# Last-batch scheduling: splitting the final key–value products on the Pool queue and spreading the early expert-tile plan across the Vector engine's last attention steps

A Trainium2 kernel in raw Bass, reviewed for correctness before it was run.

## The reference

~~~python
import numpy as np
import jax
import jax.numpy as jnp
def _softmax(x, axis=-1):
    return jax.nn.softmax(x, axis=axis)
def _gelu(x):
    return jax.nn.gelu(x, approximate=True)
def _silu(x):
    return jax.nn.silu(x)
def _sigmoid(x):
    return jax.nn.sigmoid(x)
def _layernorm(x, axis=-1, eps=1e-05):
    m = jnp.mean(x, axis=axis, keepdims=True)
    v = jnp.var(x, axis=axis, keepdims=True)
    return (x - m) / jnp.sqrt(v + eps)
def _scatter_add(tgt, idx, src, axis=0):
    return tgt.at[idx].add(src)
def _segment_sum(src, seg, n):
    return jax.ops.segment_sum(src, seg, n)
kernel_name = 'mk_decoder_preln_d1_seqx_r8_5bb291'
def setup_inputs(seed: int=0):
    np.random.seed(seed)
    _w = jnp.asarray
    def _rec_inputs():
        import jax
        import jax.numpy as jnp
        _rk = jax.random.key(seed)
        x = -0.0002928 + 1 * jax.random.normal(jax.random.fold_in(_rk, 1), (8, 256, 128), jnp.float32)
        _lenS = 256 - jax.random.randint(jax.random.fold_in(_rk, 7), (8,), 0, max(1, 256 // 4) + 1, jnp.int32)
        _lenS2 = 256 - jax.random.randint(jax.random.fold_in(_rk, 8), (8,), 0, max(1, 256 // 4) + 1, jnp.int32)
        _ctx_1024P = jax.random.normal(jax.random.fold_in(_rk, 11), (8, 16, 128), jnp.float32)
        _ctx_1024c = jax.random.dirichlet(jax.random.fold_in(_rk, 511), 0.3 * jnp.ones((16,), jnp.float32), (8, 256))
        _ctx_1024t = jnp.einsum('bsk,bkd->bsd', _ctx_1024c, _ctx_1024P)
        _ctx_1024t = _ctx_1024t * jax.lax.rsqrt(jnp.mean(jnp.square(_ctx_1024t)) + 1e-12) * 0.953939
        ctx_1024 = -1.39393e-06 + 0.999914 * (_ctx_1024t + 0.3 * jax.random.normal(jax.random.fold_in(_rk, 611), (8, 256, 128), jnp.float32))
        return (x, ctx_1024)
    x, ctx_1024 = _rec_inputs()
    def _L0_attn_setup():
        import jax, jax.numpy as jnp
        import numpy as np
        DIM = 128
        HEADS = 16
        DIM_HEAD = 64
        DIM_INNER = HEADS * DIM_HEAD
        SCALE = DIM_HEAD ** (-0.5)
        def rmsnorm(x, w):
            eps = jnp.asarray(jnp.finfo(x.dtype).eps, x.dtype)
            var = jnp.mean(jnp.square(x), axis=-1, keepdims=True)
            return x * jax.lax.rsqrt(var + eps) * w
        key = jax.random.key(seed)
        ks = jax.random.split(key, 6)
        tokens = jax.random.normal(ks[0], (2, 256, DIM), dtype=jnp.float32)
        norm_w = jnp.ones((DIM,), dtype=jnp.float32)
        Wq = jax.random.normal(ks[1], (DIM, DIM_INNER), dtype=jnp.float32) * 0.02
        Wkv = jax.random.normal(ks[2], (DIM, 2 * DIM_INNER), dtype=jnp.float32) * 0.02
        Wout = jax.random.normal(ks[3], (DIM_INNER, DIM), dtype=jnp.float32) * 0.02
        Wg = jax.random.normal(ks[4], (DIM, HEADS), dtype=jnp.float32) * 0.02
        return {'tokens': tokens, 'norm_w': norm_w, 'Wq': Wq, 'Wkv': Wkv, 'Wout': Wout, 'Wg': Wg}
    _L0_attn_all = _L0_attn_setup()
    _L0_attn_in = {k: v for k, v in _L0_attn_all.items() if k in ('norm_w', 'Wq', 'Wkv', 'Wout', 'Wg')}
    del _L0_attn_all
    def _L0_xattn_setup():
        import jax, jax.numpy as jnp
        import numpy as np
        import math
        HIDDEN = 128
        HEADS = 16
        HEAD = HIDDEN // HEADS
        SCALE_BASE = 512.0
        def _gammas(heads):
            return 1.0 - jnp.exp(jnp.linspace(math.log(1.0 / 32.0), math.log(1.0 / 512.0), heads))
        def _xpos(x, downscale):
            S, d = (x.shape[2], x.shape[3])
            half = d // 2
            base_scale = (jnp.arange(0, d, 2, dtype=jnp.float32) + 0.4 * d) / (1.4 * d)
            pos = jnp.arange(S, dtype=jnp.float32)
            scale = base_scale[None, :] ** (pos / SCALE_BASE)[:, None]
            if downscale:
                scale = 1.0 / scale
            inv_freq = 1.0 / 10000.0 ** (jnp.arange(half, dtype=jnp.float32) / half)
            sinusoid = pos[:, None] * inv_freq[None, :]
            sin = jnp.repeat(jnp.sin(sinusoid) * scale, 2, axis=-1)
            cos = jnp.repeat(jnp.cos(sinusoid) * scale, 2, axis=-1)
            x1 = x[..., ::2]
            x2 = x[..., 1::2]
            rot = jnp.stack([-x2, x1], axis=-1).reshape(x.shape)
            return x * cos + rot * sin
        def _decay_mask(S, gammas):
            n = jnp.arange(S)[:, None]
            m = jnp.arange(S)[None, :]
            diff = (n - m).astype(jnp.float32)
            mask = n >= m
            pw = jnp.maximum(diff, 0.0)[None, :, :]
            return jnp.where(mask[None, :, :], gammas[:, None, None] ** pw, 0.0)
        def retention_forward(Q, K, V):
            B, S, _ = Q.shape
            def split(x, hd):
                return x.reshape(B, S, HEADS, hd).transpose(0, 2, 1, 3)
            q = _xpos(split(Q, HEAD), downscale=False)
            k = _xpos(split(K, HEAD), downscale=True)
            v = split(V, HEAD)
            D = _decay_mask(S, _gammas(HEADS).astype(Q.dtype))
            scores = jnp.einsum('bhsd,bhtd->bhst', q, k) * D[None]
            out = jnp.einsum('bhst,bhtd->bhsd', scores, v)
            return out.transpose(0, 2, 1, 3).reshape(B, S, HEADS * HEAD)
        key = jax.random.key(seed)
        kq, kk, kv = jax.random.split(key, 3)
        B, S = (2, 256)
        return {'Q': jax.random.normal(kq, (B, S, HIDDEN), dtype=jnp.float32), 'K': jax.random.normal(kk, (B, S, HIDDEN), dtype=jnp.float32), 'V': jax.random.normal(kv, (B, S, HIDDEN), dtype=jnp.float32)}
    _L0_xattn_all = _L0_xattn_setup()
    _L0_xattn_in = {k: v for k, v in _L0_xattn_all.items() if k in ()}
    del _L0_xattn_all
    def _L0_ffn_setup():
        import jax, jax.numpy as jnp
        import numpy as np
        D = 128
        H = 512
        E = 12
        K = 3
        B, S = (1, 256)
        key = jax.random.key(seed)
        ks = jax.random.split(key, 6)
        scale = 0.02
        x = jax.random.normal(ks[0], (B, S, D), dtype=jnp.float32)
        Wg = jax.random.normal(ks[1], (D, E), dtype=jnp.float32) * scale
        Wup = jax.random.normal(ks[2], (E, D, H), dtype=jnp.float32) * scale
        bup = jax.random.normal(ks[3], (E, H), dtype=jnp.float32) * scale
        Wdown = jax.random.normal(ks[4], (E, H, D), dtype=jnp.float32) * scale
        bdown = jax.random.normal(ks[5], (E, D), dtype=jnp.float32) * scale
        return {'x': x, 'Wg': Wg, 'Wup': Wup, 'bup': bup, 'Wdown': Wdown, 'bdown': bdown}
    _L0_ffn_all = _L0_ffn_setup()
    _L0_ffn_in = {k: v for k, v in _L0_ffn_all.items() if k in ('Wg', 'Wup', 'bup', 'Wdown', 'bdown')}
    del _L0_ffn_all
    return {'x': x, 'ctx_1024': ctx_1024, 'L0_attn_norm_w': _L0_attn_in['norm_w'], 'L0_attn_Wq': _L0_attn_in['Wq'], 'L0_attn_Wkv': _L0_attn_in['Wkv'], 'L0_attn_Wout': _L0_attn_in['Wout'], 'L0_attn_Wg': _L0_attn_in['Wg'], 'L0_ffn_Wg': _L0_ffn_in['Wg'], 'L0_ffn_Wup': _L0_ffn_in['Wup'], 'L0_ffn_bup': _L0_ffn_in['bup'], 'L0_ffn_Wdown': _L0_ffn_in['Wdown'], 'L0_ffn_bdown': _L0_ffn_in['bdown']}
def reference(x, ctx_1024, L0_attn_norm_w, L0_attn_Wq, L0_attn_Wkv, L0_attn_Wout, L0_attn_Wg, L0_ffn_Wg, L0_ffn_Wup, L0_ffn_bup, L0_ffn_Wdown, L0_ffn_bdown):
    import jax
    import jax.numpy as jnp
    def _L0_attn_ref(tokens, norm_w, Wq, Wkv, Wout, Wg):
        import jax, jax.numpy as jnp
        import numpy as np
        DIM = 128
        HEADS = 16
        DIM_HEAD = 64
        DIM_INNER = HEADS * DIM_HEAD
        SCALE = DIM_HEAD ** (-0.5)
        def rmsnorm(x, w):
            eps = jnp.asarray(jnp.finfo(x.dtype).eps, x.dtype)
            var = jnp.mean(jnp.square(x), axis=-1, keepdims=True)
            return x * jax.lax.rsqrt(var + eps) * w
        b, n, _ = tokens.shape
        x = rmsnorm(tokens, norm_w)
        q = x @ Wq
        kv = x @ Wkv
        k, v = jnp.split(kv, 2, axis=-1)
        def split_heads(t):
            return t.reshape(b, n, HEADS, DIM_HEAD).transpose(0, 2, 1, 3)
        q, k, v = map(split_heads, (q, k, v))
        sim = jnp.einsum('bhid,bhjd->bhij', q, k) * SCALE
        causal_mask = jnp.triu(jnp.ones((n, n), dtype=bool), k=1)
        sim = jnp.where(causal_mask, jnp.asarray(-jnp.finfo(sim.dtype).max, sim.dtype), sim)
        attn = jax.nn.softmax(sim, axis=-1)
        out = jnp.einsum('bhij,bhjd->bhid', attn, v)
        gates = jax.nn.sigmoid(x @ Wg)
        gates = gates.transpose(0, 2, 1)[..., None]
        out = gates * out
        out = out.transpose(0, 2, 1, 3).reshape(b, n, DIM_INNER)
        return out @ Wout
    def _L0_xattn_ref(Q, K, V):
        import jax, jax.numpy as jnp
        import numpy as np
        import math
        HIDDEN = 128
        HEADS = 16
        HEAD = HIDDEN // HEADS
        SCALE_BASE = 512.0
        def _gammas(heads):
            return 1.0 - jnp.exp(jnp.linspace(math.log(1.0 / 32.0), math.log(1.0 / 512.0), heads))
        def _xpos(x, downscale):
            S, d = (x.shape[2], x.shape[3])
            half = d // 2
            base_scale = (jnp.arange(0, d, 2, dtype=jnp.float32) + 0.4 * d) / (1.4 * d)
            pos = jnp.arange(S, dtype=jnp.float32)
            scale = base_scale[None, :] ** (pos / SCALE_BASE)[:, None]
            if downscale:
                scale = 1.0 / scale
            inv_freq = 1.0 / 10000.0 ** (jnp.arange(half, dtype=jnp.float32) / half)
            sinusoid = pos[:, None] * inv_freq[None, :]
            sin = jnp.repeat(jnp.sin(sinusoid) * scale, 2, axis=-1)
            cos = jnp.repeat(jnp.cos(sinusoid) * scale, 2, axis=-1)
            x1 = x[..., ::2]
            x2 = x[..., 1::2]
            rot = jnp.stack([-x2, x1], axis=-1).reshape(x.shape)
            return x * cos + rot * sin
        def _decay_mask(S, gammas):
            n = jnp.arange(S)[:, None]
            m = jnp.arange(S)[None, :]
            diff = (n - m).astype(jnp.float32)
            mask = n >= m
            pw = jnp.maximum(diff, 0.0)[None, :, :]
            return jnp.where(mask[None, :, :], gammas[:, None, None] ** pw, 0.0)
        def retention_forward(Q, K, V):
            B, S, _ = Q.shape
            def split(x, hd):
                return x.reshape(B, S, HEADS, hd).transpose(0, 2, 1, 3)
            q = _xpos(split(Q, HEAD), downscale=False)
            k = _xpos(split(K, HEAD), downscale=True)
            v = split(V, HEAD)
            D = _decay_mask(S, _gammas(HEADS).astype(Q.dtype))
            scores = jnp.einsum('bhsd,bhtd->bhst', q, k) * D[None]
            out = jnp.einsum('bhst,bhtd->bhsd', scores, v)
            return out.transpose(0, 2, 1, 3).reshape(B, S, HEADS * HEAD)
        return retention_forward(Q, K, V)
    def _L0_ffn_ref(x, Wg, Wup, bup, Wdown, bdown):
        import jax, jax.numpy as jnp
        import numpy as np
        D = 128
        H = 512
        E = 12
        K = 3
        B, S = (1, 256)
        gate_logits = jnp.einsum('bsd,de->bse', x, Wg)
        topw, sel = jax.lax.top_k(gate_logits, K)
        topw = jax.nn.softmax(topw.astype(jnp.float32), axis=-1).astype(x.dtype)
        cw = jnp.einsum('bsk,bske->bse', topw, jax.nn.one_hot(sel, E, dtype=x.dtype))
        h = jax.nn.gelu(jnp.einsum('bsd,edh->ebsh', x, Wup) + bup[:, None, None, :], approximate=False)
        y = jnp.einsum('ebsh,ehd->ebsd', h, Wdown) + bdown[:, None, None, :]
        return jnp.einsum('bse,ebsd->bsd', cw, y)
    x = x + _L0_attn_ref(_layernorm(x, axis=-1), L0_attn_norm_w, L0_attn_Wq, L0_attn_Wkv, L0_attn_Wout, L0_attn_Wg)
    x = x + _L0_xattn_ref(_layernorm(x, axis=-1), ctx_1024, ctx_1024)
    x = x + _L0_ffn_ref(_layernorm(x, axis=-1), L0_ffn_Wg, L0_ffn_Wup, L0_ffn_bup, L0_ffn_Wdown, L0_ffn_bdown)
    return x
_drawn_inputs = setup_inputs
def setup_inputs(seed=0):
    import zlib
    import numpy as np
    out = dict(_drawn_inputs(seed))
    spreads = {'L0_attn_norm_w': (1.0, 0.6)}
    factors = {'L0_attn_Wq': 8.0,
     'L0_attn_Wkv': 8.0,
     'L0_attn_Wout': 8.0,
     'L0_attn_Wg': 8.0,
     'L0_ffn_Wg': 8.0,
     'L0_ffn_Wup': 8.0,
     'L0_ffn_bup': 64.0,
     'L0_ffn_Wdown': 8.0,
     'L0_ffn_bdown': 200.0}
    for name, (base, spread) in spreads.items():
        noise = np.random.default_rng([zlib.crc32(name.encode()), seed]).standard_normal(out[name].shape)
        drawn = base * np.exp(spread * noise) if base else spread * noise
        out[name] = jnp.asarray(drawn.astype(out[name].dtype))
    for name, factor in factors.items():
        out[name] = (out[name] * factor).astype(out[name].dtype)
    return out
~~~

## The kernel before

This version passed the check below.

Parts that the change does not touch are left out, as marked.

~~~python
from contextlib import ExitStack
import numpy as np
import concourse.bass as bass
from concourse import mybir
F32 = mybir.dt.float32
F32R = mybir.dt.float32r
BF16 = mybir.dt.bfloat16
I32 = mybir.dt.int32
ALU = mybir.AluOpType
ACT = mybir.ActivationFunctionType
AX = mybir.AxisListType
P = 128
B, S, D = 8, 256, 128
T = S // P
NT = B * T
H, DH = 16, 64
PAIRS = H // 2
BLOCKS = 3
RH, RD = 16, 8
HALF = RH * RD * RD // 2
E, HID, TOPK = 12, 512, 3
HC = HID // P
N = B * S
SLOTS = 256
HALVES = SLOTS // P
UNITS = (N * TOPK + E * (P - 1)) // P
EARLY = -(-((B - 2) * S * TOPK - E * (SLOTS - 1)) // SLOTS)
SMALL = E - 1
NEXT = -(-((B - 1) * S * TOPK - E * (SLOTS - 1)) // SLOTS)
LATE = -(-(UNITS - HALVES * NEXT - SMALL) // HALVES)
BIG = NEXT + LATE
PLAIN = NEXT
TILES = BIG + SMALL
DEPTH = 6
CAP = N + SLOTS
PAD = 2 * S + SLOTS
ROWS = E * CAP + SLOTS
ROW = D + 2
SKIP = 1 << 20
FOUT = 4
SCALE = DH ** -0.5
NEG = -3.0e38
FOUND = 3.0e38
LN_EPS = 1e-5
RMS_EPS = float(np.finfo(np.float32).eps)
ROOTS = "natural_log_exp_and_others"
GELUS = "gelu_and_others"
INPUT_SHIFT, RESIDUAL_SHIFT = 20, 40
MAX8 = 8
LGW = E + MAX8
def retention_tables():
# ... lines 52 to 59 left out
    sign = np.tile([-1.0, 1.0], half)
# ... lines 61 to 65 left out
    return np.stack(out).reshape(4, T, P, D).transpose(2, 0, 1, 3).astype(np.float32).copy()
def bc(ap, dim, n):
    shape = list(ap.shape)
    return ap.unsqueeze(dim).broadcast_to(shape[:dim] + [n] + shape[dim:])
def decoder(nc, x, ctx, norm_w, wq, wkv, wout, wg, f_wg, f_wup, f_bup, f_wdown, f_bdown, tables, out):
    with ExitStack() as stack:
        def sb(name, shape, dt=F32):
            return stack.enter_context(nc.sbuf_tensor(name, shape, dt))
        def bank(name):
            return stack.enter_context(nc.psum_tensor(name, [P, 512], F32))
        def sem(name):
            return stack.enter_context(nc.semaphore(name))
# ... lines 78 to 203 left out
        with ExitStack() as first:
            def early(name, shape):
                return first.enter_context(nc.sbuf_tensor(name, shape, F32R))
# ... lines 207 to 224 left out
        sc = stack.enter_context(nc.psum_tensor("sc", [P, 3, 512], F32))
# ... lines 226 to 249 left out
        FIRST, OTHERS = slice(0, P), slice(P, H * DH)
        LAST_CHAIN = 3
# ... lines 252 to 282 left out
        xs = nc.dram_tensor("tokens_by_expert", (ROWS, ROW), F32, kind="Internal").ap()
        ys = nc.dram_tensor("results_by_token", (TOPK * N, D), F32, kind="Internal").ap()
# ... lines 285 to 304 left out
        def _(sp):
# ... lines 306 to 310 left out
            sp.dma_start(tab[:, :, :, :], tables).then_inc(ld_tab, 16)
            sp.dma_start(ctx_b[:, :, :], ctx[0].rearrange("(t p) d -> p t d", p=P)).then_inc(ld_ctx, 16)
            sp.dma_start(wout_sb[:, :, :], wout.rearrange("(c p) d -> p c d", p=P)).then_inc(ld_wo, 16)
            sp.dma_start(fwg_sb[:, :], f_wg).then_inc(ld_wo, 16)
# ... lines 315 to 320 left out
            with sp.Fori(0, B - 1) as i:
                sp.wait_ge(p_kv, at((i, 1), T, 0))
                sp.dma_start(ctx_b[:, :, :], ctx_v[bass.ds(i + 1, 1)].rearrange("a p t d -> p (a t) d")).then_inc(ld_ctx, 16)
            def load(n):
                u = n % DEPTH
# ... lines 326 to 340 left out
            with sp.Fori(0, E) as i:
                r = sp.value_load(pad_row[0:1, bass.ds(i, 1)], min_val=0, max_val=E * CAP - PAD)
                sp.dma_start(xs[bass.ds(r, PAD), :].rearrange("(a p) w -> p a w", p=P), padding[:, :, :]).then_inc(padded, 16)
            sp.wait_ge(v_first, 1)
            for n in range(EARLY):
                load(n)
# ... lines 347 to 373 left out
        def _(pool):
# ... lines 375 to 388 left out
            for m in (tri, tri16):
                pool.affine_select(out=m[:, :], in_=m[:, :], compare_op=ALU.is_ge, fill=0.0, base=0,
                                   pattern=[[1, P]], channel_multiplier=-1).then_inc(consts, 1)
            exact = dict(allow_small_or_imprecise_dtypes=True)
            pool.iota(region[:, :], [[CAP, E]], base=0, channel_multiplier=0, **exact).then_inc(tables_ready, 1)
            pool.iota(steps256[:, :], [[SLOTS, N // SLOTS]], base=0, channel_multiplier=0, **exact).then_inc(tables_ready, 1)
            pool.iota(steps128[:, :], [[P, N // P]], base=0, channel_multiplier=0, **exact).then_inc(tables_ready, 1)
            pool.iota(tau[:, :], [[1, LATE]], base=0, channel_multiplier=0, **exact).then_inc(tables_ready, 1)
            pool.iota(result_row[:, :, :], [[P, T], [N, TOPK]], base=0, channel_multiplier=1).then_inc(tables_ready, 1)
            pool.memset(padding[:, :, 0:D], 0.0)
            pool.memset(padding[:, :, D + 1:ROW], 0.0).then_inc(tables_ready, 1)
            pool.iota(padding[:, :, D:D + 1].bitcast(I32), [[0, PAD // P], [0, 1]], base=SKIP, channel_multiplier=0).then_inc(tables_ready, 1)
            pool.affine_select(out=upto[:, :, :], in_=upto[:, :, :], compare_op=ALU.is_ge, fill=0.0, base=0,
                               pattern=[[1, E], [-1, E]], channel_multiplier=0).then_inc(tables_ready, 1)
            pool.wait_ge(tables_ready, 7)
            pool.dma_start(xs[E * CAP:ROWS, :].rearrange("(a p) w -> p a w", p=P), padding[:, 0:SLOTS // P, :]).then_inc(dispatched, 16)
            pool.memset(spare_p[:, :], 0.0).then_inc(p_cell, 1)
            pool.wait_ge(ld_tab, 16)
            pool.wait_ge(v_split, 5)
            LINKS = 3 + 1 + 3
            BASE = 6
            def rotate(b, link0, src, dst, which):
                c, s = tab[:, 2 * which], tab[:, 2 * which + 1]
                def pairs(a):
                    return a.rearrange("p t (n two) -> p t n two", two=2)
                pool.tensor_tensor(kq1[:, :, :], src[:, :, :], c, ALU.mult).then_inc(p_chain, 1)
                for a, o in ((0, 1), (1, 0)):
                    pool.tensor_tensor(pairs(kq2[:, :, :])[:, :, :, a], pairs(src[:, :, :])[:, :, :, o],
                                       pairs(s)[:, :, :, a], ALU.mult).then_inc(p_chain, 1)
                pool.wait_ge(p_chain, at(b, LINKS, BASE + link0 + 3))
                return pool.tensor_tensor(dst[:, :, :], kq1[:, :, :], kq2[:, :, :], ALU.add)
            def keys(b, at_b, link0):
                pool.wait_ge(ld_ctx, at(b, 16, 16))
                rotate(at_b, link0, ctx_b, kt, 1).then_inc(p_chain, 1)
            def outer(b):
                wait(pool, pe_RET, at(b, 4, 0))
                keys(b, b, 0)
                pool.wait_ge(p_chain, at(b, LINKS, BASE + 4))
                for t in range(T):
                    products(t, kv).then_inc(p_kv, 1)
            def products(t, into):
                k = kt[:, t, :].rearrange("p (h d) -> p h d", h=RH)
                v = ctx_b[:, t, :].rearrange("p (h e) -> p h e", h=RH)
                o = into[:, t, :, :].rearrange("p a (h d e) -> p (a h) d e", d=RD, e=RD)
                return pool.tensor_tensor(o, bc(k, 3, RD), bc(v, 2, RD), ALU.mult)
            def retained(b, t):
                for half in range(2):
                    pool.wait_ge(v_ret, at(b, 4, 2 * t + half + 1))
                    n = 2 * (2 * t + half)
                    q4, q2 = sum4[:, :, :], sum2[:, :, :]
                    pr = prod[:, half, :].rearrange("p (n d) -> p n d", d=RD)
                    pool.tensor_tensor(q4, pr[:, :, 0:4], pr[:, :, 4:8], ALU.add).then_inc(p_sum, 1)
                    pool.wait_ge(p_sum, at(b, 8, n + 1))
                    pool.tensor_tensor(q2, q4[:, :, 0:2], q4[:, :, 2:4], ALU.add).then_inc(p_sum, 1)
                    pool.wait_ge(p_sum, at(b, 8, n + 2))
                    pool.tensor_tensor(ret[:, t, half * 64:(half + 1) * 64], q2[:, :, 0], q2[:, :, 1], ALU.add).then_inc(p_ret, 1)
            def queries(b, link0=4):
                if b == B - 2:
                    pool.wait_ge(p_chain, at(b, LINKS, BASE + link0))
                pool.wait_ge(v_xn2, at(b, 1, 1))
                rotate(b, link0, xn2, qt, 0).then_inc(p_q, 1)
            def carry(n):
                return pool.tensor_tensor(spare_p[:, n:n + 1], tri[:, 0:1], tri[:, 0:1], ALU.mult)
            def pack(b):
                pool.wait_ge(v_xn3, at(b, 1, 1))
                wait(pool, dispatched, at(b, 16 * T * TOPK, 16))
                carry(0)
                for t in range(T):
                    ins = pool.tensor_copy(packed[:, t, :, 0:D], bc(xn3[:, t, :], 1, TOPK))
                ins.then_inc(p_pack, 1)
            def send(b, n):
# ... lines 460 to 477 left out
            def first_half(b, cur):
# ... lines 479 to 482 left out
                send(b, 1)
                pool.wait_ge(v_nm, at(cur, PAIRS, 4))
                carry(5)
                send(b, 2)
            def batch(b, older):
                queries(b)
                if older is not None:
                    send(older, 3)
                for t in range(T):
                    retained(b, t)
                    if older is not None:
                        send(older, 4 + t)
                keep(b)
                pack(b)
                outer(after(b))
                first_half(b, after(after(b)))
            outer(0)
            batch(0, None)
            with pool.Fori(0, B - 3) as i:
                batch((i, 1), (i, 0))
            keys(B - 1, B - 2, 4)
            queries(B - 2, 8)
            send(B - 3, 3)
            retained(B - 2, 0)
            send(B - 3, 4)
            retained(B - 2, 1)
            send(B - 3, 5)
            products(0, kv_last).then_inc(p_kv, 1)
            keep(B - 2)
            products(1, kv_last).then_inc(p_kv, 1)
            pack(B - 2)
            def scatter(n):
                u = n % DEPTH
                pool.wait_ge(p_cell, n + 1)
                pool.wait_ge(f_y, n + 1)
                carry(3).then_inc(p_cell, 1)
                for a in range(halves(n)):
                    pool.indirect_dma_start(
                        out=ys, out_offset=bass.IndirectOffsetOnAxis(ap=row_i[:, u, a:a + 1], axis=0),
                        in_=y_sb[:, u, a, :], in_offset=None,
                        bounds_check=TOPK * N - 1, oob_is_err=False).then_inc(scattered[u], 16)
            begin(B - 2)
            for n in range(3):
                send(B - 2, n)
            queries(B - 1)
            send(B - 2, 3)
            retained(B - 1, 0)
            scatter(0)
            send(B - 2, 4)
            keep(B - 1)
            send(B - 2, 5)
# ... lines 534 to 539 left out
        def _(act):
# ... lines 541 to 571 left out
            def probs(b, s):
                act.wait_ge(v_nm, at(b, PAIRS, s + 1))
                w = s % 2
                for h in (1, 0):
# ... lines 576 to 589 left out
            def kv_high(b, t):
                act.wait_ge(p_kv, at(b, T, t + 1))
                act.activation(kv_hi[:, t, :, :], kv[:, t, :, :], ACT.Copy).then_inc(a_kv, 1)
            def step(cur, prev, nxt, s):
                split = cur is not None and prev is not None and s == 2
                if prev is not None and s in (4, 7):
# ... lines 596 to 667 left out
            def up_high(n):
# ... lines 669 to 671 left out
                if n == 0:
                    act.wait_ge(v_first, 1)
                    act.wait_ge(ld_up, 16)
                if n == EARLY:
# ... lines 676 to 717 left out
        def _(pe):
            pe.wait_ge(consts, 1)
            def x_T(b):
# ... lines 721 to 723 left out
                ins.then_inc(pe_XT, 1)
            def split_product(o, lhs, rhs, last):
                for n, (l, m) in enumerate(((0, 0), (0, 1), (1, 0))):
                    ins = pe.matmul(o, lhs[l], rhs[m], start=(n == 0), stop=(last and n == 2), skip_group_check=True)
                return ins
            def qk_of(b, s, nxt):
                if s == 0:
                    pe.wait_ge(v_xlo, at(b, 1, 1))
                if s == 1:
                    pe.wait_ge(a_xT, at(b, 1, 1))
                if nxt is not None and s == 5:
                    pe.wait_ge(a_xN, at(nxt, 1, 1))
                if b == 0 and s < 2:
                    pe.wait_ge(v_split, 2 * (s + 1))
# ... lines 738 to 831 left out
            def state(b, t, half):
# ... lines 833 to 840 left out
                if b == B - 1:
                    if n == 0:
                        pe.wait_ge(p_kv, at(b, T, T))
                    if t:
                        pe.matmul(o[:, :], ones[:, :], kv_last[:, 0, half, :], start=True, stop=False)
                    pe.matmul(o[:, :], tri[:, :], kv_last[:, t, half, :], start=(t == 0), stop=True).then_inc(pe_RET, 1)
                    return
                if half == 0:
# ... lines 849 to 864 left out
            def counts(cur, b):
# ... lines 866 to 873 left out
                pe.matmul(o[2], ones16[:, :], hit16[:, 1, :], start=False, stop=True).then_inc(pe_CNT, 1)
            def step(cur, prev, nxt, older, s):
                if cur is not None:
                    scores(cur, s)
# ... lines 878 to 907 left out
                if older is not None:
                    counts(cur, older)
            def batch(cur, prev, nxt):
                for s in range(1, PAIRS):
                    step(cur, prev, nxt, None, s)
# ... lines 913 to 953 left out
            def down(n):
                if n == 0:
                    pe.wait_ge(v_first, 1)
                    pe.wait_ge(ld_dn, E * 16)
                if n == EARLY:
# ... lines 959 to 1008 left out
        def _(dve):
# ... lines 1010 to 1017 left out
            LEFT, RIGHT = slice(0, DH), slice(DH, P)
# ... lines 1019 to 1040 left out
            def first_scale(k, a, z):
                dve.tensor_scalar(ms[:, a:z], mv[:, a:z, 1], 1.0 + RMS_EPS, LN_EPS * RMS_EPS, ALU.mult, ALU.add).then_inc(v_mean2, 1)
                dve.wait_ge(v_mean2, k + 1)
                dve.wait_ge(a_guess1, k + 1)
# ... lines 1045 to 1049 left out
            CHAIN = 32
# ... lines 1051 to 1066 left out
            def maxima(b, s):
                dve.wait_ge(pe_S, at(b, PAIRS, s + 1))
                w = s % 2
                dve.tensor_reduce(nmx[:, w, 0, :], sc[:, w:w + 2, S:S + P], AX.X, ALU.max, negate=True)
                dve.tensor_reduce(nmx[:, w, 1, :], sc[:, w:w + 2, 0:S], AX.X, ALU.max, negate=True).then_inc(v_nm, 1)
            def x_low(b):
                dve.wait_ge(a_xN, at(b, 1, 1))
                dve.tensor_tensor(xN_lo[:, :], xN[:, :], xN_hi[:, :], ALU.subtract).then_inc(v_xlo, 1)
            def ratio(b, s, link):
                if s == 0:
# ... lines 1077 to 1081 left out
                dve.tensor_tensor(rg[:, s % 2, :, :].rearrange("p t (h d) -> p t h d", h=2), bc(rr[:, :, :], 3, DH),
                                  bc(gate[:, :, 2 * s:2 * s + 2], 3, DH), ALU.mult).then_inc(v_rg, 1)
            def scale_out(b, s):
                dve.wait_ge(pe_PV, at(b, PAIRS, s + 1))
                dve.tensor_tensor(oT[:, s, :, :], ob[:, 0:S].rearrange("p (t i) -> p t i", t=T),
                                  pT[:, s % 2, :, BLOCKS * P:], ALU.mult).then_inc(v_norm, 1)
            def v_out(b, n, src, t, half):
                dve.wait_ge(pe_V, at(b, 4, n))
# ... lines 1090 to 1113 left out
            def kv_low(b, t):
                dve.wait_ge(a_kv, at(b, T, t + 1))
                dve.tensor_tensor(kv_lo[:, t, :, :], kv[:, t, :, :], kv_hi[:, t, :, :], ALU.subtract).then_inc(v_kv, 1)
            def read_state(b, t, half):
                n = 2 * t + half
# ... lines 1119 to 1124 left out
                dve.tensor_tensor(prod[:, half, :].rearrange("p (h e d) -> p h e d", h=8, e=RD),
                                  state_bank(b, half)[:, :].rearrange("p (h d e) -> p h e d", h=8, d=RD),
                                  bc(q, 2, RD), ALU.mult).then_inc(v_ret, 1)
            def add_state(t, half, link):
                link(dve.tensor_reduce(ret[:, t, half * 64:(half + 1) * 64], prod[:, half, :].rearrange("p (n d) -> p n d", d=RD), AX.X, ALU.add))
# ... lines 1130 to 1136 left out
            def scale_third():
                for t in range(T):
                    ins = dve.tensor_scalar(xn3[:, t, :], xc3[:, t, :], brs3[:, t:t + 1], None, ALU.mult)
                ins.then_inc(v_xn3, 1)
            def route_a(b, link):
                dve.wait_ge(pe_LG, at(b, 1, 1))
                dve.tensor_tensor(lg[:, :, 0:E], xb[:, 0:T * E].rearrange("p (t e) -> p t e", t=T),
                                  bc(brs3[:, :], 2, E), ALU.mult).then_inc(v_lg, 1)
                dve.wait_ge(consts_v, 3)
                dve.wait_ge(v_lg, at(b, 1, 1))
                for t in range(T):
                    ins = dve.max(top[:, t, :], lg[:, t, :])
                link(ins)
                dve.tensor_tensor(dl[:, :, :], lg[:, :, 0:E], bc(top[:, :, 0], 2, E), ALU.subtract).then_inc(v_dl, 1)
            def choose(link):
                link(dve.tensor_copy(pick[:, :, 0:TOPK], top[:, :, 0:TOPK]), carry=True)
# ... lines 1153 to 1157 left out
            def route_b(b, link):
                dve.wait_ge(pe_CNT, at(b, 1, 1))
                link(dve.tensor_tensor(place[:, :, :], xb[:, 64:64 + T * E].rearrange("p (t e) -> p t e", t=T),
                                       bc(filled[:, :], 1, T), ALU.add))
                dve.tensor_tensor(slot1[:, :, :], place[:, :, :], hit[:, :, :], ALU.mult)
                dve.tensor_tensor(filled[:, :], filled[:, :], xb[:, 64 + T * E:64 + 3 * E], ALU.add).then_inc(v_filled, 1)
                dve.wait_ge(a_el, at(b, 1, 1))
                link(dve.tensor_tensor(hw[:, :, :], hit[:, :, :], el[:, :, :], ALU.mult))
                link(dve.tensor_reduce(es[:, :], hw[:, :, :], AX.X, ALU.add))
                link(dve.reciprocal(er[:, :], es[:, :]))
                dve.tensor_tensor(cwb[:, :, :], hw[:, :, :], bc(er[:, :], 2, E), ALU.mult)
            def route_c(b, link):
                dve.wait_ge(v_filled, at(b, 1, 2))
                dve.memset(spare[:, :], 0.0)
                for t in range(T):
                    ins = dve.max(last3[:, t, :], slot1[:, t, :])
                wait(dve, dispatched, at(b, 16 * T * TOPK, 16))
                link(ins)
                dve.tensor_scalar(slot_i[:, :, :], last3[:, :, 0:TOPK], -1.0, None, ALU.add)
                link(dve.tensor_tensor(same[:, :, :, :], bc(slot1[:, :, :], 2, TOPK), bc(last3[:, :, 0:TOPK], 3, E), ALU.is_equal))
                dve.tensor_copy(packed[:, :, :, D].bitcast(I32), result_row[:, :, :])
                link(dve.tensor_tensor(samew[:, :, :, :], same[:, :, :, :], bc(cwb[:, :, :], 2, TOPK), ALU.mult))
                dve.tensor_reduce(packed[:, :, :, D + 1], samew[:, :, :, :], AX.X, ALU.add).then_inc(v_slot, 1)
                link(dve.tensor_scalar(result_row[:, :, :], result_row[:, :, :], float(S), None, ALU.add))
            def step(cur, prev, nxt, older, s, link):
                if (w := lagged(cur, prev, s, 1)) and (s != 2 if cur is not None else s < 1):
                    ratio(*w, link)
                if cur is not None:
                    maxima(cur, s)
                    if s == 4 and nxt is not None:
                        x_low(nxt)
                if older is not None and s == 0:
                    choose(link)
                if cur is None and s == 0:
                    tokens(0)
                if older is not None and s == 1 and cur is not None:
                    route_b(older, link)
                if prev is not None:
                    if s == 2 and cur is not None:
                        for t in range(T):
                            kv_low(prev, t)
                    if s == 3:
                        first_residual(prev, link)
                    if s in (4, 5):
                        read_state(prev, s - 4, 0)
                    if s == 6:
                        second_residual(prev, link)
                    if s == 7:
                        deviation(prev, 1, link)
                        route_a(prev, link)
                if (cur is not None or prev is not None) and (w := lagged(cur, prev, s, 2)) and (cur is not None or s < 2):
                    scale_out(*w)
                if older is not None and s == 1 and cur is None:
                    route_b(older, link)
                if cur is not None and s == 1:
                    v_out(cur, 1, zb, 1, 1)
                    v_out(cur, 3, tb[0], 0, 1)
                if prev is not None:
                    if s in (4, 5):
                        read_state(prev, s - 4, 1)
                    if s == 4:
                        deviation(prev, 0, link)
                if older is not None and s == 0:
                    scale_third()
                if cur is not None and s == 1:
                    ratio(cur, 1, link)
                if older is not None and s == 1:
                    route_c(older, link)
            def batch(cur, prev, nxt, link):
                for s in range(2, PAIRS):
                    step(cur, prev, nxt, None, s, link)
                    if s == 2 and nxt is not None:
                        norm_in(nxt)
                for s in range(2):
                    step(nxt, cur, None, prev, s, link)
            def low_q(c):
                dve.scalar_tensor_tensor(wqk_lo[:, 0, c], wq_sb[:, c], SCALE, wqk_hi[:, 0, c], ALU.mult, ALU.subtract).then_inc(v_split, 1)
            def low_k(c):
                dve.tensor_tensor(wqk_lo[:, 1, c], wkv_sb[:, c], wqk_hi[:, 1, c], ALU.subtract).then_inc(v_split, 1)
            norm_in(0)
            dve.wait_ge(tables_ready, 8)
            dve.tensor_copy(filled[:, :], region[:, :]).then_inc(v_filled, 1)
            dve.wait_ge(a_wqk, 1)
            low_q(FIRST)
# ... lines 1242 to 1249 left out
            dve.wait_ge(a_hi_wv, 1)
            dve.tensor_tensor(wv_lo[:, :], wkv_sb[:, H * DH:], wv_hi[:, :], ALU.subtract).then_inc(v_split, 1)
            dve.wait_ge(ld_xs, 16)
            n1[0] += 1
# ... lines 1254 to 1264 left out
            M = N // SLOTS
            def tile_ends(link, todo):
                link(dve.tensor_tensor(uptot[:, :, :], upto[:, :, :], bc(todo, 1, E), ALU.mult))
                link(dve.tensor_reduce(ends[:, :], uptot[:, :, :], AX.X, ALU.add))
            def first_rows(link, total, size):
                link(dve.tensor_tensor(begun[:, :], total, ends[:, :], ALU.subtract))
                link(dve.scalar_tensor_tensor(base[:, 0:E], begun[:, :], float(size), region[:, :], ALU.mult, ALU.add))
                link(dve.tensor_tensor(jump[:, :], base[:, 1:E + 1], base[:, 0:E], ALU.subtract))
            def experts_past(link, n):
                link(dve.tensor_tensor(past[:, 0:n, :], bc(ends[:, :], 1, n), bc(tau[:, 0:n], 2, E), ALU.is_le))
                link(dve.tensor_tensor(moved[:, 0:n, :], past[:, 0:n, :], bc(jump[:, :], 1, n), ALU.mult))
            def tile_rows(link, n, table, size):
                dve.tensor_reduce(eid[:, 0:n], past[:, 0:n, :], AX.X, ALU.add)
                link(dve.tensor_reduce(rows[:, 0:n], moved[:, 0:n, :], AX.X, ALU.add))
                dve.tensor_scalar(table[:, 1, :], eid[:, 0:n], float(E - 1), None, ALU.min)
                link(dve.scalar_tensor_tensor(rows[:, 0:n], tau[:, 0:n], float(size), rows[:, 0:n], ALU.mult, ALU.add))
                return dve.tensor_scalar(table[:, 0, :], rows[:, 0:n], base[:, 0:1], float(E * CAP), ALU.add, ALU.min)
            def early_plan(part, link):
                if part == 0:
                    link(dve.scalar_tensor_tensor(count[:, :], filled[:, :], float(1 - SLOTS), region[:, :], ALU.add, ALU.subtract))
                    link(dve.tensor_tensor(more[:, :, :], bc(count[:, :], 2, M), bc(steps256[:, :], 1, E), ALU.is_gt))
                    link(dve.tensor_reduce(whole[:, :], more[:, :, :], AX.X, ALU.add))
                if part == 1:
                    tile_ends(link, whole[:, :])
                    link(dve.tensor_tensor(ahead[:, :], ends[:, :], whole[:, :], ALU.subtract))
                    link(dve.tensor_scalar(ahead[:, :], ahead[:, :], -1.0, float(EARLY), ALU.mult, ALU.add))
                    link(dve.scalar_tensor_tensor(used[:, :], ahead[:, :], 0.0, whole[:, :], ALU.max, ALU.min))
                if part == 2:
                    first_rows(link, whole[:, :], SLOTS)
                    experts_past(link, EARLY)
                    tile_rows(link, EARLY, first_plan, SLOTS).then_inc(v_first, 1)
            def later_plan(part, link):
                if part == 0:
                    link(dve.scalar_tensor_tensor(count[:, :], filled[:, :], float(1 - SLOTS), region[:, :], ALU.add, ALU.subtract))
                    link(dve.tensor_tensor(more[:, :, :], bc(count[:, :], 2, M), bc(steps256[:, :], 1, E), ALU.is_gt))
                    link(dve.tensor_reduce(whole[:, :], more[:, :, :], AX.X, ALU.add))
                    link(dve.tensor_tensor(tiles_of[:, :], whole[:, :], used[:, :], ALU.subtract))
                if part == 1:
                    tile_ends(link, tiles_of[:, :])
                    first_rows(link, whole[:, :], SLOTS)
                if part == 2:
                    experts_past(link, NEXT - EARLY)
                    tile_rows(link, NEXT - EARLY, next_plan, SLOTS).then_inc(v_next, 1)
                if part == 3:
                    take(link, NEXT - EARLY)
            def take(link, tiles):
                link(dve.tensor_tensor(ahead[:, :], tiles_of[:, :], ends[:, :], ALU.subtract))
                link(dve.tensor_scalar(ahead[:, :], ahead[:, :], float(tiles), 0.0, ALU.add, ALU.max))
                link(dve.tensor_tensor(ahead[:, :], ahead[:, :], tiles_of[:, :], ALU.min))
                link(dve.tensor_tensor(used[:, :], used[:, :], ahead[:, :], ALU.add))
            def late_plan(part, link):
                if part == 0:
                    link(dve.scalar_tensor_tensor(count[:, :], filled[:, :], float(-P), region[:, :], ALU.add, ALU.subtract))
                    link(dve.tensor_tensor(more[:, :, :], bc(count[:, :], 2, M), bc(steps256[:, :], 1, E), ALU.is_gt))
                    link(dve.tensor_reduce(whole[:, :], more[:, :, :], AX.X, ALU.add))
                    link(dve.tensor_tensor(tiles_of[:, :], whole[:, :], used[:, :], ALU.subtract))
                if part == 1:
                    tile_ends(link, tiles_of[:, :])
                    first_rows(link, whole[:, :], SLOTS)
                if part == 2:
                    experts_past(link, LATE)
                    tile_rows(link, LATE, plan, SLOTS).then_inc(v_plan, 1)
            def late_small_plan(part, link):
                if part == 0:
                    link(dve.tensor_tensor(count[:, :], filled[:, :], region[:, :], ALU.subtract))
                    link(dve.tensor_tensor(more128[:, :, :], bc(count[:, :], 2, N // P), bc(steps128[:, :], 1, E), ALU.is_gt))
                    link(dve.tensor_reduce(units[:, :], more128[:, :, :], AX.X, ALU.add))
                if part == 1:
                    take(link, LATE)
                    link(dve.scalar_tensor_tensor(tiles_of[:, :], used[:, :], float(-HALVES), units[:, :], ALU.mult, ALU.add))
                if part == 2:
                    tile_ends(link, tiles_of[:, :])
                if part == 3:
                    first_rows(link, units[:, :], P)
                if part == 4:
                    experts_past(link, E)
                if part == 5:
                    link(tile_rows(link, E, small_plan, P))
                    dve.tensor_tensor(plan[:, 0, LATE - 1:LATE], plan[:, 0, LATE - 1:LATE], small_plan[:, 0, SMALL:E], ALU.min).then_inc(v_plan, 1)
# ... lines 1344 to 1354 left out
            def tokens(n):
                u = n % DEPTH
                table, k = place_of(n)
                if not plain(n):
                    dve.wait_ge(f_hi, n + 1)
                    dve.tensor_tensor(xgT_lo[:, n % 2, :], ffn_T[:, 0:SLOTS], xgT_hi[:, n % 2, :], ALU.subtract)
                if n == 0:
                    dve.wait_ge(v_first, 1)
                if n == EARLY:
                    dve.wait_ge(v_next, 1)
                if n == NEXT:
# ... lines 1366 to 1372 left out
                elif n >= PLAIN:
                    dve.wait_ge(f_w, n + 1)
                    dve.tensor_tensor(wup_lo[:, n % 2, :], wup_all[:, bass.ds(expert[n], 1), :].rearrange("p a n -> p (a n)"), wup_hi[:, n % 2, :], ALU.subtract).then_inc(f_xg, 1)
                if n >= DEPTH:
                    dve.wait_ge(scattered[u], results_before(n))
                a = slice(0, halves(n))
                if plain(n):
                    dve.wait_ge(ld_e[u], (n // DEPTH + 1) * 16)
                dve.tensor_copy(row_i[:, u, a], xg[:, u, a, D].bitcast(I32))
                dve.tensor_copy(weight[:, u, a], xg[:, u, a, D + 1]).then_inc(f_row, 1)
            def results(n):
                u = n % DEPTH
                if n == 0:
                    dve.wait_ge(ld_bd, 16)
                dve.wait_ge(f_dn, n + 1)
                h = halves(n)
                link(dve.tensor_tensor(y_sb[:, u, 0:h, :], ffn_out(n)[:, 0:h * D].rearrange("p (a d) -> p a d", a=h),
                                  bdn_sb[:, bass.ds(expert[n], 1), :].broadcast_to([P, h, D]), ALU.add))
                for a in range(h):
                    ins = dve.tensor_scalar(y_sb[:, u, a, :], y_sb[:, u, a, :], weight[:, u, a:a + 1], None, ALU.mult)
                ins.then_inc(f_y, 1)
            b = B - 1
            link = chain()
            for s in range(2, PAIRS):
                if s == 2:
                    dve.wait_ge(v_filled, B - 1)
                    dve.tensor_copy(pad_row[:, :], filled[:, :]).then_inc(v_pad, 1)
                step(b, b - 1, None, None, s, link)
                if s in (2, 3, 5):
                    early_plan((2, 3, 5).index(s), link)
            for s in range(2):
                step(None, b, None, b - 1, s, link)
            later_plan(0, link)
            first_residual(b, link)
            tokens(1)
            deviation(b, 0, link)
            read_state(b, 0, 0)
            read_state(b, 0, 1)
            tokens(2)
            results(0)
            later_plan(1, link)
            for half in range(2):
                read_state(b, 1, half)
                dve.wait_ge(v_ret, at(b, 4, half + 3))
                add_state(1, half, link)
                if half == 0:
                    later_plan(2, link)
            second_residual(b, link)
            tokens(3)
            deviation(b, 1, link)
            route_a(b, link)
            choose(link)
            scale_third()
            results(1)
# ... lines 1427 to 1432 left out
            for n in range(LAST_CHAIN + 1, TILES):
                fresh = n + 1 in (EARLY, NEXT)
                if fresh:
                    results(n - 1)
                if n + 1 < TILES:
                    tokens(n + 1)
                if n in (LAST_CHAIN + 1, LAST_CHAIN + 2):
                    late_plan(n - LAST_CHAIN, link)
                if EARLY <= n < EARLY + 7:
                    late_small_plan(n - EARLY, link)
                if not fresh:
                    results(n - 1)
# ... lines 1445 to 1459 left out
_INS = ['x', 'ctx_1024', 'L0_attn_norm_w', 'L0_attn_Wq', 'L0_attn_Wkv', 'L0_attn_Wout', 'L0_attn_Wg', 'L0_ffn_Wg',
        'L0_ffn_Wup', 'L0_ffn_bup', 'L0_ffn_Wdown', 'L0_ffn_bdown']
def kernel(**inputs):
# ... lines 1463 to 1469 left out
    for name, a in arrays.items():
        args.append(nc.dram_tensor(name, a.shape, mybir.dt.from_np(a.dtype), kind="ExternalInput").ap())
    args.append(nc.dram_tensor("out_0", (B, S, D), F32, kind="ExternalOutput").ap())
# ... lines 1473 to 1476 left out
~~~

## The change

The change rebalances work in the last attention batch. The outer products for the last batch's retention state are cut into four half-size Pool instructions, each released by the row maxima of one attention step, so they fill gaps between the retention sums and token scatters. The Vector engine's plan for the first expert tiles is cut into seven short parts placed between the steps' time-critical work. The update of `used`, which only the next plan needs, moves off the path to `v_first`.

~~~diff
--- before.py
+++ after.py
@@ -430,8 +430,15 @@
                 k = kt[:, t, :].rearrange("p (h d) -> p h d", h=RH)
                 v = ctx_b[:, t, :].rearrange("p (h e) -> p h e", h=RH)
                 o = into[:, t, :, :].rearrange("p a (h d e) -> p (a h) d e", d=RD, e=RD)
                 return pool.tensor_tensor(o, bc(k, 3, RD), bc(v, 2, RD), ALU.mult)
+            def last_products(s, t, half):
+                pool.wait_ge(v_nm, at(B - 1, PAIRS, s + 1))
+                heads = slice(half * (RH // 2) * RD, (half + 1) * (RH // 2) * RD)
+                k = kt[:, t, heads].rearrange("p (h d) -> p h d", h=RH // 2)
+                v = ctx_b[:, t, heads].rearrange("p (h e) -> p h e", h=RH // 2)
+                o = kv_last[:, t, half, :].rearrange("p (h d e) -> p h d e", d=RD, e=RD)
+                return pool.tensor_tensor(o, bc(k, 3, RD), bc(v, 2, RD), ALU.mult)
             def retained(b, t):
                 for half in range(2):
                     pool.wait_ge(v_ret, at(b, 4, 2 * t + half + 1))
                     n = 2 * (2 * t + half)
@@ -502,15 +509,17 @@
                 batch((i, 1), (i, 0))
             keys(B - 1, B - 2, 4)
             queries(B - 2, 8)
             send(B - 3, 3)
+            last_products(4, 0, 0)
             retained(B - 2, 0)
             send(B - 3, 4)
+            last_products(5, 0, 1).then_inc(p_kv, 1)
             retained(B - 2, 1)
             send(B - 3, 5)
-            products(0, kv_last).then_inc(p_kv, 1)
+            last_products(6, 1, 0)
             keep(B - 2)
-            products(1, kv_last).then_inc(p_kv, 1)
+            last_products(7, 1, 1).then_inc(p_kv, 1)
             pack(B - 2)
             def scatter(n):
                 u = n % DEPTH
                 pool.wait_ge(p_cell, n + 1)
@@ -1179,8 +1188,9 @@
                 link(dve.tensor_tensor(samew[:, :, :, :], same[:, :, :, :], bc(cwb[:, :, :], 2, TOPK), ALU.mult))
                 dve.tensor_reduce(packed[:, :, :, D + 1], samew[:, :, :, :], AX.X, ALU.add).then_inc(v_slot, 1)
                 link(dve.tensor_scalar(result_row[:, :, :], result_row[:, :, :], float(S), None, ALU.add))
             def step(cur, prev, nxt, older, s, link):
+                last = cur is not None and prev is not None and nxt is None
                 if (w := lagged(cur, prev, s, 1)) and (s != 2 if cur is not None else s < 1):
                     ratio(*w, link)
                 if cur is not None:
                     maxima(cur, s)
@@ -1199,15 +1209,21 @@
                     if s == 3:
                         first_residual(prev, link)
                     if s in (4, 5):
                         read_state(prev, s - 4, 0)
+                        if last:
+                            early_plan(2 * s - 7, link)
                     if s == 6:
                         second_residual(prev, link)
+                        if last:
+                            early_plan(5, link)
                     if s == 7:
                         deviation(prev, 1, link)
                         route_a(prev, link)
                 if (cur is not None or prev is not None) and (w := lagged(cur, prev, s, 2)) and (cur is not None or s < 2):
                     scale_out(*w)
+                if last and s in (4, 5):
+                    early_plan(2 * s - 6, link)
                 if older is not None and s == 1 and cur is None:
                     route_b(older, link)
                 if cur is not None and s == 1:
                     v_out(cur, 1, zb, 1, 1)
@@ -1285,15 +1301,21 @@
                     link(dve.tensor_tensor(more[:, :, :], bc(count[:, :], 2, M), bc(steps256[:, :], 1, E), ALU.is_gt))
                     link(dve.tensor_reduce(whole[:, :], more[:, :, :], AX.X, ALU.add))
                 if part == 1:
                     tile_ends(link, whole[:, :])
-                    link(dve.tensor_tensor(ahead[:, :], ends[:, :], whole[:, :], ALU.subtract))
-                    link(dve.tensor_scalar(ahead[:, :], ahead[:, :], -1.0, float(EARLY), ALU.mult, ALU.add))
+                if part == 2:
+                    link(dve.tensor_tensor(begun[:, :], whole[:, :], ends[:, :], ALU.subtract))
+                    link(dve.scalar_tensor_tensor(base[:, 0:E], begun[:, :], float(SLOTS), region[:, :], ALU.mult, ALU.add))
+                if part == 3:
+                    link(dve.tensor_tensor(jump[:, :], base[:, 1:E + 1], base[:, 0:E], ALU.subtract))
+                    link(dve.tensor_tensor(past[:, 0:EARLY, :], bc(ends[:, :], 1, EARLY), bc(tau[:, 0:EARLY], 2, E), ALU.is_le))
+                if part == 4:
+                    link(dve.tensor_tensor(moved[:, 0:EARLY, :], past[:, 0:EARLY, :], bc(jump[:, :], 1, EARLY), ALU.mult))
+                if part == 5:
+                    tile_rows(link, EARLY, first_plan, SLOTS).then_inc(v_first, 1)
+                if part == 6:
+                    link(dve.tensor_scalar(ahead[:, :], begun[:, :], float(EARLY), None, ALU.add))
                     link(dve.scalar_tensor_tensor(used[:, :], ahead[:, :], 0.0, whole[:, :], ALU.max, ALU.min))
-                if part == 2:
-                    first_rows(link, whole[:, :], SLOTS)
-                    experts_past(link, EARLY)
-                    tile_rows(link, EARLY, first_plan, SLOTS).then_inc(v_first, 1)
             def later_plan(part, link):
                 if part == 0:
                     link(dve.scalar_tensor_tensor(count[:, :], filled[:, :], float(1 - SLOTS), region[:, :], ALU.add, ALU.subtract))
                     link(dve.tensor_tensor(more[:, :, :], bc(count[:, :], 2, M), bc(steps256[:, :], 1, E), ALU.is_gt))
@@ -1397,12 +1419,13 @@
                 if s == 2:
                     dve.wait_ge(v_filled, B - 1)
                     dve.tensor_copy(pad_row[:, :], filled[:, :]).then_inc(v_pad, 1)
                 step(b, b - 1, None, None, s, link)
-                if s in (2, 3, 5):
-                    early_plan((2, 3, 5).index(s), link)
+                if s == 2:
+                    early_plan(0, link)
             for s in range(2):
                 step(None, b, None, b - 1, s, link)
+            early_plan(6, link)
             later_plan(0, link)
             first_residual(b, link)
             tokens(1)
             deviation(b, 0, link)
~~~

## The check

The check is the build for the chip, then a run in the instruction-level simulator with its race detector on. The run must end, and the outputs must be finite and agree with the reference within bounds. The ways it can end:

A. it passes
B. a data race: two accesses to the same memory (SBUF, PSUM or DRAM) that nothing orders, a PSUM bank conflict among them
C. a semaphore race: a wait that different increments can meet, or an increment or clear that is not ordered with a wait and can change what the wait sees
D. deadlock or hang: instructions wait on each other for ever, whether the build finds the cycle, the simulator stops, or the run times out
E. NaN or inf turns up in an output or on the way
F. wrong values: finite, but they differ from the reference by more than the check allows
G. a read of memory that was never written or still holds another tile's data, or an access out of bounds
H. the build refuses the kernel: no space, an operand or instruction that the hardware rules do not allow, or a check of the builder such as low-precision accumulation
I. the chip stops the program with an error

## The review, before the run

**`kv_last` (Pool writes, PE reads).**
- With `RH // 2` = 8, `heads` is 0:64 or 64:128. `k` and `v` become [P, 8, 8], and `kv_last[:, t, half, :]` (512 elements) becomes [P, 8, 8, 8].
- The old `products` wrote `p (a h) d e`, with `a` as the half. The four pieces therefore cover the same bytes in the same layout.
- PE reads only after `pe.wait_ge(p_kv, at(b, T, T))`, which is 16. `outer(0)` to `outer(B - 2)` give 14, and the pieces at steps 5 and 7 give 15 and 16.
- The pieces at steps 4 and 6 carry no increment. Each is covered by a later Pool instruction that does. `pack` already relies on this, since only its last `tensor_copy` increments.
- Other visible `p_kv` waits (SP's context reload, ACT's `kv_high`) need at most 14.

**Inputs of `last_products`.** `queries(B - 2, 8)` waits `p_chain` at `at(B - 2, 7, 14)`. The count is 10 after `outer(B - 2)`, and `keys(B - 1, B - 2, 4)` adds four, so `kt` is complete. `ctx_b` was waited for in `keys` and is not reloaded again.

**Deadlock through the new `v_nm` waits.** They ask for 61, 62, 63 and 64. The Vector engine makes 8 × 8 = 64 increments.
- Step 4: `maxima(cur, 4)` precedes `read_state(prev, 0, 0)` in Vector order. The wait for 61 is met before the `v_ret` that `retained(B - 2, 0)` needs.
- Step 5: `maxima` again precedes both `read_state` calls. `retained(B - 2, 0)`, which frees `prod`, is already ahead in the Pool queue.
- Steps 6 and 7: `second_residual(B - 2)` needs the `retained` results, which are queued before `last_products(6, 1, 0)`. `keep(B - 2)` waits only for `maxima` at step 6, which precedes `second_residual`, and for `v_x2`, which `second_residual` itself increments. `pack(B - 2)` needs `v_xn3`, made after step 7.
- PE's `state(B - 1, ...)` waits for 16 in the tail, after the scores. No visible cycle remains.

**When `last` is true.** It also holds in `step(nxt, cur, None, prev, s, link)`, but only for `s` 0 and 1. The plan calls need `s` 4, 5 or 6. Those occur with `nxt` None only in the final loop, after `early_plan` is defined. Order: part 0 after step 2, `2*s-7` and `2*s-6` give 1, 2, 3, 4, then 5 at step 6, then 6 after the tail steps.

**Plan dataflow.**
- `whole`, `ends`, `begun`, `base`, `jump`, `past` and `moved` are each linked before use.
- Links total 3+2+2+2+1+2+2 = 14, the same as before (3+4+7).
- Part 6 reads `begun` and `whole` after `route_b` and `route_c`, which touch neither. It runs before `later_plan(0)` overwrites `whole` and reads `used`.
- `filled` changes in `route_b`, but only part 0 reads it.
- `EARLY` is 7 and `LATE` is 14, so the `tau[:, 0:EARLY]` slice is in range.

**Numerics.** The old `ahead` was -(ends - whole) + EARLY. The new one is (whole - ends) + EARLY, on small integers exact in fp32. The clamp to 0 and `whole` is unchanged.

**`v_first` arrives later**, at step 6 instead of the end of step 5. `tokens(0)` waits for it only in the tail, and SP only loads after it. ACT's `up_high(0)` and PE's `down(0)` also wait on it. A cycle would need one of them queued before work that `maxima(6)` or `second_residual` requires. Their call sites are hidden, but the expert work starts in the tail on the Vector side.

**PSUM.** The parts inserted between the two `read_state` calls only delay reads. Bank release is still by `v_ret` and `v_norm`.

**Least trust:** the storage of `kv_last`, now first written before `retained(B - 2, 0)`. If its hidden allocation reuses another buffer's bytes, the earlier write could race. The wait on step 4's maxima orders it behind all PE work up to those scores, which makes this unlikely. Next is the later `v_first` for ACT.

Chances: A 0.87, B 0.04, C 0.01, D 0.04, E 0.005, F 0.02, G 0.005, H 0.005, I 0.005.

Forecast: A.

## The result

The version passed the check. It also gave the right result on a Trainium2 chip.

## An earlier try

An earlier version of this change failed with a data race:

~~~text
RaceCondition: Single-core race (core 0)
WRITE(spare_p) without proper synchronization with prior op WRITE(spare_p) which is Pool instruction #274, but this WRITE is only synchronized with Pool instructions through #272.
Prior Instruction I-1051 :  PL TensorTensor wait:S[v_nm]>=63 out=[dt.float32@spare_p_set+6:[[9, 128], [1, 1]]] in=[dt.float32@tri_set:[[128, 128], [1, 1]], dt.float32@tri_set:[[128, 128], [1, 1]]] op=AluOpType.mult 
Current Instruction I-1057 :  PL TensorTensor wait:S[v_nm]>=64 out=[dt.float32@spare_p_set+6:[[9, 128], [1, 1]]] in=[dt.float32@tri_set:[[128, 128], [1, 1]], dt.float32@tri_set:[[128, 128], [1, 1]]] op=AluOpType.mult 
~~~

From that version to this one:

~~~diff
--- before.py
+++ after.py
@@ -427,19 +427,18 @@
                 for t in range(T):
                     products(t, kv).then_inc(p_kv, 1)
             def products(t, into):
                 k = kt[:, t, :].rearrange("p (h d) -> p h d", h=RH)
                 v = ctx_b[:, t, :].rearrange("p (h e) -> p h e", h=RH)
                 o = into[:, t, :, :].rearrange("p a (h d e) -> p (a h) d e", d=RD, e=RD)
                 return pool.tensor_tensor(o, bc(k, 3, RD), bc(v, 2, RD), ALU.mult)
             def last_products(s, t, half):
                 pool.wait_ge(v_nm, at(B - 1, PAIRS, s + 1))
-                carry(6)
                 heads = slice(half * (RH // 2) * RD, (half + 1) * (RH // 2) * RD)
                 k = kt[:, t, heads].rearrange("p (h d) -> p h d", h=RH // 2)
                 v = ctx_b[:, t, heads].rearrange("p (h e) -> p h e", h=RH // 2)
                 o = kv_last[:, t, half, :].rearrange("p (h d e) -> p h d e", d=RD, e=RD)
                 return pool.tensor_tensor(o, bc(k, 3, RD), bc(v, 2, RD), ALU.mult)
             def retained(b, t):
                 for half in range(2):
                     pool.wait_ge(v_ret, at(b, 4, 2 * t + half + 1))
                     n = 2 * (2 * t + half)
~~~

## Which parts matter

Each of these was run through the same check:

- the change without its part at lines 506 to 512 (from `retained(B - 2, 0)`) of the kernel before: passed the check
- the change without its part at lines 1289 to 1405 (from `link(dve.tensor_tensor(ahead[:, :], ends[:, :], whole[:, :], ALU.subtr`) of the kernel before: failed with a data race ("RaceCondition: Single-core race (core 0) / WRITE(first_plan) without proper synchronization with prior op READ(first_plan) which is SP_sequencer instruction #167, but this WRITE is only synchronized with SP_sequencer instructions through #66. / Prior Instruction I-122 :  SP TensorLoad wait:S[v_first]>=1 out=[R[SP_tmp_load_first_plan_121]] in=[dt.int32@first_plan_set:[[14, 1], [1, 1]]] ")

## Why

The riskiest places are the four Pool pieces and the plan that now runs inside `step`. Both have runs beside them.

**Scratch writes by Pool.** The earlier try began each `last_products` with `carry(6)`, a write of `spare_p[:, 6:7]`. The two instructions in the report wait on `v_nm` for 63 and 64. With `at(B - 1, PAIRS, s + 1)` = 56 + s + 1, these are the calls for steps 6 and 7.
- Between the step 4 and 5 calls lies `retained(B - 2, 0)`, and between those for 5 and 6 lies `retained(B - 2, 1)`. Each makes Pool wait on its own later work, for example `pool.wait_ge(p_sum, at(b, 8, n + 2))`.
- Between steps 6 and 7 lies only `keep(B - 2)`. The report shows that nothing there orders the two writes: the later one is synchronised "only" through #272, the earlier is #274.
- The cell gets the same product each time, and no shown line reads it. The check refuses it all the same. The fix deletes the carry. The wait then falls to the product, and the four products write four different slices of `kv_last`.

**Pieces without an increment.** PE waits `pe.wait_ge(p_kv, at(b, T, T))`, which is 16. Seven `outer` calls give 14, and the pieces for steps 5 and 7 give 15 and 16. The report counts synchronisation as "through" a Pool instruction, so a wait on a later one covers those before it. Moving the last increment to the step 6 piece would leave the step 7 piece, which writes `kv_last[:, 1, 1, :]`, outside what this wait covers (not run).

**Inputs.** `queries(B - 2, 8)` waits for `p_chain` at 42 + 14 = 56. That is the count after `outer(B - 2)` (52) and the four links of `keys(B - 1, B - 2, 4)`, so `kt` is complete.

**Progress.** In Vector's code, `maxima(cur, s)` comes before `read_state` and `second_residual` of the same step. Each new Pool wait on `v_nm` is therefore met before the Vector work that needs Pool's later results.

**One write of `first_plan`.** SP reads the table once `v_first` is 1, and nothing shown tells Vector that the read is over. The run without the part at lines 1289 to 1405 shows the danger.
- That range holds the old plan bodies and the old call site, while the calls inside `step` stay. At step 4, `early_plan(2 * s - 6, link)` is `early_plan(2)`, the old part that fills the table.
- After step 5 the loop calls part 2 again. The second write meets SP's load, as reported.
- In the passing version, part 5 at step 6 is the only writer shown, and the loop keeps only part 0.

**Plan values.** Parts run 0, 1, 2, 3, 4, 5, 6. The new `ahead` is `begun` + EARLY = `whole` - `ends` + EARLY, equal to the old expression on small integers. Part 6 runs before `later_plan(0, link)`, which overwrites `whole` and reads `used`. Placing it after would read `used` before any write shown (not run).

**Independence.** The change without the new Pool calls passed, so the plan split does not need them.

**Not settled.** `keep`, `send`, `chain` and the allocation of `kv_last` are on left-out lines. No run shows whether the schedule is faster, and the report does not say which instruction #272 is.

## On a chip

This version also gave the right result on a Trainium2 chip, so the values are not left open beyond what one result can show. Ordering among Pool instructions rests on the simulator's race detector and the code: the Trainium skill's GPSIMD Engine Reference says consecutive Pool instructions are no barrier between its eight cores, and here each piece reads and writes along its own partitions. Nothing shown gives a time.

## The review in hindsight

The forecast was right. The deciding steps were counting `p_kv` to 16, noting that the uncounted pieces are "covered by a later Pool instruction that does", and placing `maxima` before `read_state` for the `v_nm` waits of steps 4 and 5 and before `second_residual` for that of step 6. Listing which `early_plan` part runs where, and that `last` is true with `s` 4 to 6 only in the final loop, closed the place where the run with a part left out failed.

Two steps were looser than they look. "Links total ... 14, the same as before (3+4+7)" miscounts: the old part 1 had two links in `tile_ends`, two on `ahead` and one on `used`, so the old total was 15. The new form saves one link by reusing `begun`. The tail builds its own `link = chain()`, and the check passed, so nothing followed from it.

Second, "`keep(B - 2)` waits only for `maxima` at step 6" is stated as fact, although its body is left out.

## What to carry to other kernels

When work on one engine is cut into pieces, check what orders any scratch cell that each piece writes: the check refused two Pool writes of one cell that nothing ordered, even though no shown line reads it. Waits that some pairs of calls get from code between them may be absent for one pair. When calls move from one place to another, list every caller left and make sure that a table handed over by a semaphore is not written again before its reader is known to be done. For a compute instruction without an increment, check that the reader waits for a later counted compute instruction of the same engine; this does not carry over to DMAs, which do not complete in the order of their queue.
